# A change to a kernel

A Trainium2 kernel in Tile for eight cores. Each change is traced through the code before it is run; then its result is given, and at the end why.

## The inputs

From the reference program:

~~~python
kernel_name = 'mk_decoder_postln_d1_seqx_r8_e45917'
~~~

The reference program's inputs, by name, type and shape, before any split over the cores:

~~~text
x: bfloat16 [4, 256, 128]
ctx_1024: bfloat16 [4, 512, 128]
L0_attn_Wq: bfloat16 [128, 128]
L0_attn_bq: bfloat16 [128]
L0_attn_Wk: bfloat16 [128, 128]
L0_attn_bk: bfloat16 [128]
L0_attn_Wv: bfloat16 [128, 128]
L0_attn_bv: bfloat16 [128]
L0_attn_Wo: bfloat16 [128, 128]
L0_attn_bo: bfloat16 [128]
L0_xattn_Wq: bfloat16 [128, 128]
L0_xattn_bq: bfloat16 [128]
L0_xattn_Wk: bfloat16 [128, 128]
L0_xattn_bk: bfloat16 [128]
L0_xattn_Wv: bfloat16 [128, 128]
L0_xattn_bv: bfloat16 [128]
L0_ffn_Wr: bfloat16 [8, 128]
L0_ffn_br: bfloat16 [8]
L0_ffn_W1: bfloat16 [8, 512, 128]
L0_ffn_b1: bfloat16 [8, 512]
L0_ffn_W2: bfloat16 [8, 128, 512]
L0_ffn_b2: bfloat16 [8, 128]
~~~

## The kernel

This version passes the check below.

~~~python
import numpy as np
import ml_dtypes
import concourse.bass as bass
from concourse import mybir
BF = mybir.dt.bfloat16
F32 = mybir.dt.float32
U32 = mybir.dt.uint32
ALU = mybir.AluOpType
ACT = mybir.ActivationFunctionType
ET = mybir.EngineType
G8 = [list(range(8))]
AX = mybir.AxisListType
EPS = 1e-5
def input_shard_spec():
    batch = ("core_a", "core_b")
    every = ("core_a", "core_b", "hbm")
    return {
        "x": (batch, None, None),
        "ctx_1024": (batch, None, None),
        "L0_ffn_W1": (every, None, None),
        "L0_ffn_W2": (every, None, None),
        "L0_ffn_b1": (every, None),
    }
ISQ = float(1.0 / np.sqrt(8.0))
REPS = float(np.sqrt(128.0 * EPS))
R128 = float(np.sqrt(128.0))
LIM_LO = 1e-25
LIM_HI = 1e25
def _tables():
    eye = np.eye(128)
    cen = eye - 1.0 / 128
    drop = eye.copy()
    drop[:, 0] -= 1.0
    drop[0, :] = 0.0
    eps = np.full((128, 2), EPS)
    eps[:, 0] = np.asarray(eps[:, 0], dtype=ml_dtypes.bfloat16).astype(np.float64)
    eps[:, 1] = EPS - eps[:, 0]
    tab_b = np.concatenate([cen, drop, eps, np.ones((128, 1)), np.full((128, 1), -1.0 / 128)], axis=1)
    io = np.broadcast_to(np.arange(8, dtype=np.float64)[None, :], (128, 8))
    row = np.arange(128)
    m = np.zeros((128, 2, 192))
    for p in range(2):
        for cc in range(2):
            key = 2 * (64 * cc + row % 64) + row // 64
            i = np.arange(128) if cc == 0 else np.arange(64, 128)
            delta = (2 * i + p)[None, :] - key[:, None]
            lg = np.where(delta > 0, -0.25 * np.log(np.maximum(delta, 1).astype(np.float64)), 0.0)
            m[:, p, 128 * cc : 128 * cc + len(i)] = np.where(delta < 0, -1e30, lg / ISQ)
    tab_a = np.concatenate([io, m.reshape(128, 384)], axis=1)
    return tab_a.astype(ml_dtypes.bfloat16), tab_b.astype(ml_dtypes.bfloat16)
def kernel(tc, ins, outs):
    nc = tc.nc
    out = outs[0]
    tab_a, tab_b = _tables()
    tab_a_d = nc.inline_tensor(tab_a, name="tab_a")
    tab_b_d = nc.inline_tensor(tab_b, name="tab_b")
    mm = nc.tensor.matmul
    tp = nc.tensor.transpose
    dve = nc.vector
    act = nc.scalar
    pool = nc.gpsimd
    with (
        tc.tile_pool(name="sb", bufs=1) as sb,
        tc.tile_pool(name="ps", bufs=1, space=bass.MemoryType.PSUM) as ps,
        tc.manual_schedule(engines={ET.PE, ET.Activation, ET.DVE, ET.SP, ET.Pool}),
    ):
        def S(shape, dt, name):
            return sb.tile(shape, dt, name=name, tag=name)
        def big(name, shape=(128, 512), dt=F32):
            return ps.tile(list(shape), dt, name=name, tag="big", bufs=4)
        def misc(name, shape, dt=F32):
            return ps.tile(list(shape), dt, name=name, tag="misc", bufs=3)
        dum = ps.tile([128, 512], F32, name="dum", tag="dum", bufs=1)
        x = S([128, 2, 128], BF, "x")
        ta = S([128, 392], BF, "ta")
        hm = S([128, 4], F32, "hm")
        w1n = S([128, 4], BF, "w1n")
        onet = S([128, 128], BF, "onet")
        epst = S([128, 128], BF, "epst")
        tb = S([128, 260], BF, "tb")
        wq = S([128, 128], BF, "wq")
        wk = S([128, 128], BF, "wk")
        wv = S([128, 128], BF, "wv")
        wo = S([128, 128], BF, "wo")
        w1 = S([128, 4, 128], BF, "w1")
        w2 = S([128, 128, 4], BF, "w2")
        ctx = S([128, 4, 128], BF, "ctx")
        wqx = S([128, 128], BF, "wqx")
        wkx = S([128, 128], BF, "wkx")
        wvx = S([128, 128], BF, "wvx")
        wrp = S([128, 128], BF, "wrp")
        b1 = S([128, 4], BF, "b1")
        bq = S([128, 1], BF, "bq")
        bv = S([128, 1], BF, "bv")
        bo = S([128, 1], BF, "bo")
        bqx = S([128, 1], BF, "bqx")
        bkx = S([128, 1], BF, "bkx")
        bvx = S([128, 1], BF, "bvx")
        b2p = S([128, 128], BF, "b2p")
        brp = S([1, 9], BF, "brp")
        ident_t = S([128, 128], BF, "ident_t")
        ident = ident_t[:]
        wrs = S([128, 9], BF, "wrs")
        dmk = S([128, 1], F32, "dmk")
        wz = S([128, 512], BF, "wz")
        va = S([128, 2, 16, 9], BF, "va")
        pc1 = S([128, 16, 128], BF, "pc1")
        ohp = S([128, 128], BF, "ohp")
        col = lambda k: ins[k].rearrange("(p o) -> p o", o=1)
        row = lambda k: ins[k].rearrange("(o d) -> o d", o=1)
        ld = nc.sync.dma_start
        pl = pool.dma_start
        act.preload_act_table_set("natural_log_exp_and_others")
        with nc.allow_non_contiguous_dma(reason="bias columns"):
            ld(out=x[:], in_=ins["x"][0].rearrange("(p c) d -> p c d", c=2))
            pt = nc.tensor.partition_id() % 2
            pl(out=bq[:], in_=col("L0_attn_bq"))
            pl(out=b1[:], in_=ins["L0_ffn_b1"][0].rearrange("(p c) -> p c", c=4))
            pool.memset(ident, 0.0)
            pool.affine_select(
                out=ident, in_=ident, compare_op=ALU.not_equal, fill=1.0, base=0,
                pattern=[[-1, 128]], channel_multiplier=1,
            )
            dve.memset(wz[:], 0.0)
            dve.memset(brp[:], 0.0)
            dve.memset(brp[0:1, 8:9], 1.0)
            dve.memset(wrp[:], 0.0)
            dve.memset(b2p[:], 0.0)
            dve.memset(ohp[:], 0.0)
            dve.memset(onet[:], 1.0)
            dve.memset(wrs[:], 0.0)
            dve.memset(dmk[:], 1.0)
            dve.memset(dmk[0:1, :], 0.0)
            dve.memset(epst[:], EPS)
            dve.memset(va[:], 1.0)
            pv = dve.partition_id() % 2
            dve.memset(pc1[:, 0:8, 0:64], 0.0)
            dve.tensor_reduce(hm[:], ident.rearrange("p (j h e) -> p h j e", j=4, h=4), axis=AX.XY, op=ALU.add)
            ld(out=wq[:], in_=ins["L0_attn_Wq"][:, :])
            ld(out=wk[:], in_=ins["L0_attn_Wk"][:, :])
            ld(out=ta[:], in_=tab_a_d[:, :])
            ld(out=w1[:], in_=ins["L0_ffn_W1"][0].rearrange("(p c) d -> p c d", c=4))
            ld(out=wv[:], in_=ins["L0_attn_Wv"][:, :])
            ld(out=ctx[:], in_=ins["ctx_1024"][0].rearrange("(p c) d -> p c d", c=4))
            ld(out=wqx[:], in_=ins["L0_xattn_Wq"][:, :])
            ld(out=wkx[:], in_=ins["L0_xattn_Wk"][:, :])
            ld(out=w2[:], in_=ins["L0_ffn_W2"][0].rearrange("d (p c) -> d p c", c=4))
            ld(out=wvx[:], in_=ins["L0_xattn_Wv"][:, :])
            ld(out=tb[:], in_=tab_b_d[:, :])
            ld(out=wo[:], in_=ins["L0_attn_Wo"][:, :])
            ld(out=brp[0:1, 0:8], in_=row("L0_ffn_br"))
            ld(out=wrp[0:8, :], in_=ins["L0_ffn_Wr"][:, :])
            ld(out=bkx[:], in_=col("L0_xattn_bk"))
            ld(out=bvx[:], in_=col("L0_xattn_bv"))
            ld(out=b2p[0:8, :], in_=ins["L0_ffn_b2"][:, :])
            pl(out=bqx[:], in_=col("L0_xattn_bq"))
            pool.tensor_scalar(w1n[:], w1[:, :, 0], -1.0, None, op0=ALU.mult)
            pool.tensor_tensor(w1[:, :, 0], w1[:, :, 0], b1[:], op=ALU.add)
            pl(out=bv[:], in_=col("L0_attn_bv"))
            wqm = S([128, 128], BF, "wqm")
            pool.tensor_tensor(wqm[:], wqx[:], wqx[:, 0:1].to_broadcast([128, 128]), op=ALU.subtract)
            pool.tensor_copy(wqm[:, 0:1], bqx[:])
            pl(out=bo[:], in_=col("L0_attn_bo"))
        iota8 = ta[:, 0:8]
        msks = ta[:, 8:392].rearrange("p (v f) -> p v f", v=2)
        cen = tb[:, 0:128]
        drop = tb[:, 128:256]
        ones_l = tb[:, 258:259].to_broadcast([128, 128])
        eps_l = [tb[:, 256 + k : 257 + k].to_broadcast([128, 128]) for k in range(2)]
        nmean = tb[:, 259:260]
        def warm(n, cols=512):
            for _ in range(n):
                mm(dum[:, 0:cols], lhsT=wz[:, 0:128], rhs=wz[:, 0:cols], start=True, stop=True)
        warm(1)
        warm(2, 128)
        xT = S([128, 2, 2, 64], BF, "xT")
        xps = []
        for c in range(2):
            t = misc("xt_ps%d" % c, [128, 128], BF)
            tp(t[:], x[:, c, :], ident)
            xps.append(t)
        warm(4, 128)
        act.copy(xT[:, :, 0, :], xps[0][:].rearrange("p (k i) -> p k i", k=2))
        dve.tensor_copy(xT[:, :, 1, :], xps[1][:].rearrange("p (k i) -> p k i", k=2))
        q_ps = misc("q_ps", [128, 128])
        xq = xT[:, :, bass.ds(pt, 1), :].rearrange("p k c i -> p (k c) i")
        mm(q_ps[:], lhsT=wq[:], rhs=xq, start=True, stop=True)
        k_ps = misc("k_ps", [128, 256])
        mm(k_ps[:], lhsT=wk[:], rhs=xT[:].rearrange("p k c i -> p (k c i)"), start=True, stop=True)
        qm = S([128, 4, 128], BF, "qm")
        kT = S([128, 2, 128], BF, "kT")
        mk = S([128, 1, 192], BF, "mk")
        mx = S([128, 1, 128], BF, "mx")
        xo = S([128, 2, 1, 64], BF, "xo")
        bqf = S([128, 1], F32, "bqf")
        dve.tensor_copy(bqf[:], bq[:])
        act.copy(kT[:, 0, :], k_ps[:, 0:128])
        act.copy(kT[:, 1, :], k_ps[:, 128:256])
        for h in (0, 2):
            dve.scalar_tensor_tensor(
                qm[:, h : h + 2, :],
                q_ps[:].unsqueeze(1).to_broadcast([128, 2, 128]),
                bqf[:, 0:1],
                hm[:, h : h + 2].unsqueeze(2).to_broadcast([128, 2, 128]),
                op0=ALU.add,
                op1=ALU.mult,
            )
        dve.tensor_copy(mk[:], msks[:, bass.ds(pv, 1), :])
        dve.memset(pc1[:, 8:16, 0:64], 0.0)
        dve.tensor_copy(xo[:], xT[:, :, bass.ds(pv, 1), :])
        w1_ps = misc("w1_ps", [128, 4, 128])
        m1 = S([128, 4, 128], BF, "m1")
        m2 = S([128, 512], BF, "m2")
        we1 = S([128, 8, 512], BF, "we1")
        we2 = S([128, 8, 512], BF, "we2")
        def w1_prep(c):
            mm(w1_ps[:, c, :], lhsT=w1[:, c, :], rhs=ident, start=(c == 0), stop=False, skip_group_check=True)
            mm(w1_ps[:, c, :], lhsT=w1n[:, c : c + 1].to_broadcast([128, 128]), rhs=ident, start=False, stop=True, skip_group_check=True)
        warm(4, 128)
        hd = lambda j: slice(4 * j, 4 * j + 4)
        pc0 = S([128, 16, 128], BF, "pc0")
        s0 = [[big("s0_0", [128, 2, 128]), misc("s0_0b", [128, 2, 128])]] + [big("s0_%d" % j, [128, 4, 128]) for j in (1, 2, 3)]
        def sc0(j, t, h0, h1):
            mm(t[:], lhsT=kT[32 * j : 32 * j + 32, 0, :], rhs=qm[32 * j : 32 * j + 32, h0:h1, :], start=True, stop=True)
        def exp0(j):
            act.activation(pc0[:, hd(j), :], s0[j][:], ACT.Exp, scale=ISQ)
        def decay(j, eng=dve):
            eng.tensor_tensor(pc0[:, hd(j), :], pc0[:, hd(j), :], mx[:].to_broadcast([128, 4, 128]), op=ALU.mult)
        sc0(0, s0[0][0], 0, 2)
        sc0(0, s0[0][1], 2, 4)
        for j in (1, 2, 3):
            sc0(j, s0[j], 0, 4)
        for c in range(4):
            w1_prep(c)
        v_ps = misc("v_ps", [128, 2, 128])
        for cc in range(2):
            mm(v_ps[:, cc, :], lhsT=xT[:, cc, :, :].rearrange("p c i -> p (c i)"), rhs=wv[:], start=(cc == 0), stop=True, skip_group_check=True)
        for h in (0, 2):
            if h == 2:
                act.activation(mx[:], mk[:, :, 0:128], ACT.Exp, scale=ISQ)
            act.activation(pc0[:, h : h + 2, :], s0[0][h // 2][:], ACT.Exp, scale=ISQ)
        for j in range(1, 4):
            exp0(j)
        decay(0)
        dve.tensor_copy(m1[:], w1_ps[:])
        dve.tensor_copy(va[:, :, :, 0:8], v_ps[:].rearrange("p c (h e) -> p c h e", e=8))
        decay(1)
        s1 = [big("s1_%d" % j, [128, 4, 64]) for j in range(3)] + [misc("s1_3", [128, 4, 64])]
        def pre1(j):
            mm(s1[j][:], lhsT=ident, rhs=mk[:, :, 128:192].to_broadcast([128, 4, 64]), start=True, stop=False)
        def sc1(j):
            mm(s1[j][:], lhsT=kT[32 * j : 32 * j + 32, 1, :], rhs=qm[32 * j : 32 * j + 32, :, 64:128], start=False, stop=True)
        def exp1(j):
            act.activation(pc1[:, hd(j), 64:128], s1[j][:], ACT.Exp, scale=ISQ)
        ctw_ps = big("ctw_ps", [128, 640], BF)
        ctw = S([128, 640], BF, "ctw")
        cT = ctw[:, 0:512]
        wvT = ctw[:, 512:640]
        aux_ps = ps.tile([128, 144], F32, name="aux_ps", tag="dum", bufs=1)
        oA = misc("oA", [128, 12, 9])
        oB = misc("oB", [128, 4, 9])
        ob = lambda h: oA[:, h, :] if h < 12 else oB[:, h - 12, :]
        def av(j, cc):
            pc = pc0 if cc == 0 else pc1
            for h in range(4 * j, 4 * j + 4):
                mm(ob(h), lhsT=pc[:, h, :], rhs=va[:, cc, h, :], start=(cc == 0 and h in (0, 12)), stop=(cc == 1), skip_group_check=True)
        am = S([128, 128], BF, "am")
        gb = S([128, 1], F32, "gb")
        wrT = S([128, 8], BF, "wrT")
        mcol = S([128, 1], BF, "mcol")
        bof = S([128, 1], BF, "bof")
        rd = S([128, 16], F32, "rd")
        rng = S([128, 2, 16], F32, "rng")
        okc = S([128, 1], BF, "okc")
        flg = S([1, 1], mybir.dt.int32, "flg")
        on = S([128, 16, 8], BF, "on")
        wom = S([128, 1], F32, "wom")
        womb = S([128, 1], BF, "womb")
        mm(aux_ps[:, 0:128], lhsT=wkx[:], rhs=wqx[:], start=True, stop=True, skip_group_check=True)
        mm(aux_ps[:, 128:129], lhsT=wkx[:], rhs=bqx[:], start=False, stop=True, skip_group_check=True)
        pre1(0)
        pre1(1)
        sc1(0)
        sc1(1)
        decay(2, pool)
        pre1(3)
        pre1(2)
        sc1(2)
        sc1(3)
        mm(aux_ps[:, 130:131], lhsT=wvx[:], rhs=nmean, start=False, stop=True, skip_group_check=True)
        mm(aux_ps[:, 129:130], lhsT=wo[:], rhs=bv[:], start=False, stop=True, skip_group_check=True)
        av(0, 0)
        for c in range(4):
            tp(ctw_ps[:, 128 * c : 128 * c + 128], ctx[:, c, :], ident)
        tp(ctw_ps[:, 512:640], wvx[:], ident)
        av(1, 0)
        decay(3)
        for j in range(4):
            exp1(j)
        act.copy(ctw[:], ctw_ps[:])
        dve.tensor_reduce(wom[:], wo[:], axis=AX.X, op=ALU.add)
        dve.tensor_scalar(am[:], aux_ps[:, 0:128], aux_ps[:, 0:1], None, op0=ALU.subtract)
        dve.tensor_copy(am[:, 0:1], aux_ps[:, 128:129])
        av(0, 1)
        av(3, 0)
        av(1, 1)
        av(2, 0)
        av(2, 1)
        av(3, 1)
        w2_ps = big("w2_ps", [128, 4, 128])
        for c in range(4):
            mm(w2_ps[:, c, :], lhsT=w2[:, :, c], rhs=cen, start=(c == 0), stop=True, skip_group_check=True)
        mm(aux_ps[:, 132:140], lhsT=wrp[:], rhs=ident[:, 0:8], start=False, stop=True, skip_group_check=True)
        with tc.collective(replica_groups=G8, shared_outs=[we1[:], we2[:]], sems=2) as cc_:
            r1, r2 = cc_.sems
            i1 = cc_.remote_dma_broadcast_einops(we1[:], m1[:].rearrange("p c f -> p (c f)"), remote_sem=r1, repeat="R p f -> S p R f")
            dve.reciprocal(rd[:, 0:12], oA[:, :, 8])
            dve.reciprocal(rd[:, 12:16], oB[:, :, 8])
            dve.tensor_tensor(on[:, 0:12, :], oA[:, :, 0:8], rd[:, 0:12].unsqueeze(2).to_broadcast([128, 12, 8]), op=ALU.mult)
            dve.tensor_tensor(on[:, 12:16, :], oB[:, :, 0:8], rd[:, 12:16].unsqueeze(2).to_broadcast([128, 4, 8]), op=ALU.mult)
            dve.tensor_copy(mcol[:], aux_ps[:, 130:131])
            dve.tensor_tensor(bof[:], aux_ps[:, 129:130], bo[:], op=ALU.add)
            dve.tensor_scalar(womb[:], wom[:], -1.0 / 128, None, op0=ALU.mult)
            dve.tensor_scalar(rng[:, 0, :], rd[:], LIM_LO, None, op0=ALU.is_ge)
            gb_ps = big("gb_ps", [128, 1])
            mm(gb_ps[:], lhsT=wqm[:], rhs=bkx[:], start=True, stop=True)
            act.copy(gb[:], gb_ps[:])
            act.copy(m2[:], w2_ps[:].rearrange("p c f -> p (c f)"))
            i2 = cc_.remote_dma_broadcast_einops(we2[:], m2[:], remote_sem=r2, repeat="R p f -> S p R f")
            cc_.wait_inc(r1, i1, acquire=[we1[:]])
            cc_.wait_inc(r2, i2, acquire=[we2[:]])
        g_ps = big("g_ps", [128, 512])
        mm(g_ps[:], lhsT=am[:], rhs=cT, start=True, stop=True)
        g = S([128, 512], BF, "g")
        act.activation(g[:], g_ps[:], ACT.Identity, bias=gb[:, 0:1])
        vx = S([128, 4, 128], BF, "vx")
        vxp = [big("vx_ps%d" % h, [128, 2, 128]) for h in range(2)]
        def vxmm(k):
            t = vxp[k // 2][:, k % 2, :]
            ck = cT[:, 128 * k : 128 * k + 128]
            mm(t, lhsT=ck, rhs=wvT, start=(k % 2 == 0), stop=False, skip_group_check=True)
            mm(t, lhsT=ck, rhs=mcol[:, 0:1].to_broadcast([128, 128]), start=False, stop=False, skip_group_check=True)
            mm(t, lhsT=bvx[:, 0:1].to_broadcast([128, 128]), rhs=cen, start=False, stop=True, skip_group_check=True)
        vxmm(0)
        oT_ps = misc("oT_ps", [128, 128], BF)
        oT = S([128, 128], BF, "oT")
        tp(oT_ps[:], on[:].rearrange("p h e -> p (h e)"), ident)
        dve.tensor_copy(oT[:], oT_ps[:])
        vcT_ps = misc("vcT_ps", [128, 128])
        mm(vcT_ps[:], lhsT=cen, rhs=xo[:].rearrange("p k c i -> p (k c i)"), start=True, stop=False)
        mm(vcT_ps[:], lhsT=cen, rhs=bof[:, 0:1].to_broadcast([128, 128]), start=False, stop=False)
        ss1_ps = misc("ss1_ps", [128, 128])
        for k in range(2):
            mm(ss1_ps[:], lhsT=eps_l[k], rhs=onet[:], start=(k == 0), stop=False)
        vxmm(1)
        mm(vcT_ps[:], lhsT=womb[:, 0:1].to_broadcast([128, 128]), rhs=oT[:], start=False, stop=False)
        mm(vcT_ps[:], lhsT=wo[:], rhs=oT[:], start=False, stop=True)
        sq1 = S([128, 128], BF, "sq1")
        vtT = S([128, 128], BF, "vtT")
        act.activation(sq1[:], vcT_ps[:], ACT.Square)
        dve.tensor_copy(vx[:, 0:2, :], vxp[0][:])
        dve.tensor_copy(vtT[:], vcT_ps[:])
        dve.tensor_copy(wrT[:], aux_ps[:, 132:140])
        dve.tensor_copy(wrs[:, 0:8], aux_ps[:, 132:140])
        dve.tensor_copy(wrs[0:1, 0:9], brp[0:1, 0:9])
        dve.scalar_tensor_tensor(rng[:, 1, :], rd[:], LIM_HI, rng[:, 0, :], op0=ALU.is_le, op1=ALU.mult, accum_out=okc[:, 0:1])
        vxmm(2)
        mm(ss1_ps[:], lhsT=ones_l, rhs=sq1[:], start=False, stop=True)
        vxmm(3)
        act.activation(ss1_ps[0:1, :], ss1_ps[0:1, :], ACT.Ln, scale=1.0 / 128)
        act.activation(vtT[0:1, :], ss1_ps[0:1, :], ACT.Exp, scale=0.5)
        dve.tensor_copy(vx[:, 2:4, :], vxp[1][:])
        b2m = S([128, 2], F32, "b2m")
        b2c = S([128, 128], BF, "b2c")
        wu = ps.tile([128, 512], F32, name="wu_ps", tag="dum", bufs=1)
        def warm2(n):
            for _ in range(n):
                mm(wu[:, 0:128], lhsT=wz[:, 0:128], rhs=wz[:, 0:128], start=True, stop=True)
        ok_ps = misc("ok_ps", [128, 1])
        mm(ok_ps[:], lhsT=ones_l, rhs=okc[:], start=True, stop=True)
        dve.tensor_scalar(flg[:], ok_ps[0:1, :], 2047.5, None, op0=ALU.is_lt)
        warm2(1)
        z = S([128, 4, 128], BF, "z")
        for c in range(4):
            z_ps = big("z_ps%d" % c, [128, 128])
            mm(z_ps[:], lhsT=g[:, 128 * c : 128 * c + 128], rhs=vtT[:], start=True, stop=True)
            if c % 2 == 0:
                act.activation(z[:, c, :], z_ps[:], ACT.Relu)
            else:
                dve.tensor_scalar(z[:, c, :], z_ps[:], 0.0, None, op0=ALU.max)
        dve.tensor_reduce(b2m[:, 0:1], b2p[:], axis=AX.X, op=ALU.add)
        dve.tensor_scalar(b2m[:, 1:2], b2m[:, 0:1], -1.0 / 128, None, op0=ALU.mult)
        dve.tensor_scalar(b2c[:], b2p[:], b2m[:, 1:2], None, op0=ALU.add)
        uT_ps = misc("uT_ps", [128, 128])
        mm(uT_ps[:], lhsT=drop, rhs=vtT[:], start=True, stop=False)
        u_ps = misc("u_ps", [128, 137])
        mm(u_ps[:, 0:128], lhsT=vtT[:], rhs=drop, start=True, stop=False, skip_group_check=True)
        ss2_ps = misc("ss2_ps", [128, 128])
        for k in range(2):
            mm(ss2_ps[:], lhsT=eps_l[k], rhs=sq1[:], start=(k == 0), stop=False)
        mm(ss2_ps[:], lhsT=eps_l[0], rhs=epst[:], start=False, stop=False)
        warm2(1)
        for c in range(4):
            mm(uT_ps[:], lhsT=vx[:, c, :], rhs=z[:, c, :], start=False, stop=(c == 3))
        sq2 = S([128, 128], BF, "sq2")
        utT = S([128, 128], BF, "utT")
        utl = S([128, 128], BF, "utl")
        uth = S([128, 128], BF, "uth")
        act.activation(sq2[:], uT_ps[:], ACT.Square)
        act.activation(uth[:], uT_ps[:], ACT.Copy, scale=dmk[:, 0:1])
        dve.tensor_copy(utT[:], uT_ps[:])
        dve.tensor_tensor(utl[:], uT_ps[:], uth[:], op=ALU.subtract)
        for c in range(2):
            mm(u_ps[:, 0:128], lhsT=z[:, c, :], rhs=vx[:, c, :], start=False, stop=False, skip_group_check=True)
        warm2(2)
        mm(ss2_ps[:], lhsT=ones_l, rhs=sq2[:], start=False, stop=True)
        act.activation(ss2_ps[0:1, :], ss2_ps[0:1, :], ACT.Ln, scale=1.0 / 128)
        act.activation(utT[0:1, :], ss2_ps[0:1, :], ACT.Exp, scale=0.5)
        for c in range(2, 4):
            mm(u_ps[:, 0:128], lhsT=z[:, c, :], rhs=vx[:, c, :], start=False, stop=(c == 3), skip_group_check=True)
        warm2(3)
        lg_ps = u_ps[:, 128:137]
        mm(lg_ps[:, 0:8], lhsT=utl[:], rhs=wrT[:], start=False, stop=False, skip_group_check=True)
        mm(lg_ps, lhsT=utT[:], rhs=wrs[:], start=False, stop=True, skip_group_check=True)
        hs = [S([128, 4, 128], BF, "hs%d" % e) for e in range(8)]
        hp = [None] * 8
        for e in range(7):
            hp[e] = big("h_ps%d" % e, [128, 4, 128])
        hp7 = [big("h_ps7%d" % k, [128, 2, 128]) for k in range(2)]
        us = S([128, 128], F32, "us")
        s2c = S([128, 1], F32, "s2c")
        m8 = S([128, 8], F32, "m8")
        i8 = S([128, 8], U32, "i8")
        oh = S([128, 8], F32, "oh")
        ohb = S([128, 8], BF, "ohb")
        acc = S([128, 129], F32, "acc")
        accs = [S([128, 128], F32, "accA"), S([128, 128], F32, "accB")]
        ohT = S([128, 128], BF, "ohT")
        utm = S([128, 4, 128], BF, "utm")
        def hid(e):
            r = utT[:] if e < 4 else utm[:, e - 4, :]
            for c in range(4):
                mm(hp[e][:, c, :], lhsT=we1[:, e, 128 * c : 128 * c + 128], rhs=r, start=(c == 0), stop=True, skip_group_check=True)
        def yy(e, y=None, start=True, stop=True):
            if y is None:
                y = misc("y%d" % e, [128, 128])
            for c in range(4):
                mm(y[:], lhsT=hs[e][:, c, :], rhs=we2[:, e, 128 * c : 128 * c + 128], start=(start and c == 0), stop=(stop and c == 3))
            return y
        def comb(e, y, dst, prev):
            dve.scalar_tensor_tensor(dst, y[:], oh[:, e : e + 1], prev, op0=ALU.mult, op1=ALU.add)
        def relu_a(e):
            act.activation(hs[e][:], hp[e][:], ACT.Relu)
        def relu_d(e):
            dve.tensor_scalar(hs[e][:], hp[e][:], 0.0, None, op0=ALU.max)
        hid(0)
        dve.max(m8[:], lg_ps[:, 0:8])
        dve.max_index(i8[:], m8[:], lg_ps[:, 0:8])
        dve.tensor_copy(s2c[:], lg_ps[:, 8:9])
        idx = i8[:, 0:1].to_broadcast([128, 8])
        dve.tensor_tensor(ohb[:], iota8, idx, op=ALU.is_equal)
        dve.tensor_tensor(oh[:], iota8, idx, op=ALU.is_equal)
        pool.tensor_scalar(ohp[:, 0:8], oh[:], s2c[:, 0:1], None, op0=ALU.mult)
        dve.tensor_scalar(acc[:, 128:129], s2c[:], REPS, None, op0=ALU.mult)
        dve.tensor_copy(us[:], u_ps[:, 0:128])
        for e in range(3):
            relu_a(e)
            if e == 2:
                mk_ps = ps.tile([128, 4, 128], F32, name="mk_ps", tag="dum", bufs=1)
                for k in range(4):
                    mm(mk_ps[:, k, :], lhsT=ohb[:, 4 + k : 5 + k].to_broadcast([128, 128]), rhs=ident, start=(k == 0), stop=True, skip_group_check=True)
            hid(e + 1)
        relu_a(3)
        for k in (0, 2):
            dve.tensor_tensor(utm[:, k : k + 2, :], mk_ps[:, k : k + 2, :], utT[:].unsqueeze(1).to_broadcast([128, 2, 128]), op=ALU.mult)
        y0 = yy(0)
        comb(0, y0, accs[0][:], us[:])
        y1 = yy(1)
        dve.tensor_scalar(accs[1][:], y1[:], oh[:, 1:2], None, op0=ALU.mult)
        hid(4)
        relu_a(4)
        hid(5)
        y2 = yy(2)
        comb(2, y2, accs[0][:], accs[0][:])
        relu_d(5)
        hid(6)
        relu_a(6)
        redo_flag = nc.values_load(
            flg[0:1, 0:1],
            engines={ET.PE, ET.Activation, ET.DVE},
            skip_runtime_bounds_check_because="the flag is only compared with zero",
        )
        y3 = yy(3)
        oh_ps = ps.tile([128, 128], F32, name="oh_ps", tag="dum", bufs=1)
        mm(oh_ps[:], lhsT=ohp[:], rhs=ident, start=True, stop=True)
        act.copy(ohT[:], oh_ps[:])
        for c in range(4):
            mm(hp7[c // 2][:, c % 2, :], lhsT=we1[:, 7, 128 * c : 128 * c + 128], rhs=utm[:, 3, :], start=(c % 2 == 0), stop=True, skip_group_check=True)
        act.activation(hs[7][:, 0:2, :], hp7[0][:], ACT.Relu)
        dve.tensor_scalar(hs[7][:, 2:4, :], hp7[1][:], 0.0, None, op0=ALU.max)
        comb(3, y3, accs[1][:], accs[1][:])
        dve.tensor_tensor(accs[0][:], accs[0][:], accs[1][:], op=ALU.add)
        yl = yy(4, stop=False)
        yy(5, yl, start=False, stop=False)
        mm(yl[:], lhsT=ohT[:], rhs=b2c[:], start=False, stop=False)
        yy(6, yl, start=False, stop=False)
        yy(7, yl, start=False)
        dve.tensor_tensor(acc[:, 0:128], yl[:], accs[0][:], op=ALU.add)
        ss3 = S([128, 1], F32, "ss3")
        sqj = S([128, 129], F32, "sqj")
        sd = S([128, 2], F32, "sd")
        dve.scalar_tensor_tensor(sqj[:], acc[:], 1.0, acc[:], op0=ALU.mult, op1=ALU.mult, accum_out=ss3[:, 0:1])
        act.activation(sd[:, 1:2], ss3[:, 0:1], ACT.Ln)
        act.activation(sd[:, 0:1], sd[:, 1:2], ACT.Exp, scale=-0.5)
        fin = S([128, 128], BF, "fin")
        dve.tensor_scalar(fin[:], acc[:, 0:128], sd[:, 0:1], R128, op0=ALU.mult, op1=ALU.mult)
        with tc.If(redo_flag != 0):
            mk1 = S([128, 128], BF, "f_mk1")
            dve.memset(mk1[:, 0:64], -1e30)
            dve.tensor_copy(mk1[:, 64:128], mk[:, 0, 128:192])
            mks = [mk[:, 0, 0:128], mk1[:]]
            nones = S([128, 128], BF, "f_nones")
            dve.memset(nones[:], -1.0)
            mx16 = S([128, 16], F32, "f_max")
            mhi = S([128, 4, 128], BF, "f_mhi")
            mlo = S([128, 4, 128], BF, "f_mlo")
            mdg = S([128, 4, 128], F32, "f_mdg")
            fp0 = S([128, 16, 128], BF, "f_p0")
            fp1 = S([128, 16, 128], BF, "f_p1")
            fps = [fp0, fp1]
            for j in range(4):
                r = slice(32 * j, 32 * j + 32)
                for h in range(4):
                    t = big("f_s%d_%d" % (j, h), [128, 2, 128])
                    for c in range(2):
                        mm(t[:, c, :], lhsT=mks[c], rhs=ident, start=(c == 0), stop=False, skip_group_check=True)
                    for c in range(2):
                        mm(t[:, c, :], lhsT=qm[r, h, :], rhs=kT[r, c, :], start=False, stop=True, skip_group_check=True)
                    dve.tensor_reduce(mx16[:, 4 * j + h : 4 * j + h + 1], t[:], axis=AX.XY, op=ALU.max)
            for j in range(4):
                r = slice(32 * j, 32 * j + 32)
                for h in range(4):
                    dve.tensor_scalar(mdg[:, h, :], ident, mx16[:, 4 * j + h : 4 * j + h + 1], None, op0=ALU.mult)
                dve.tensor_copy(mhi[:], mdg[:])
                dve.tensor_tensor(mlo[:], mdg[:], mhi[:], op=ALU.subtract)
                for c in range(2):
                    t = big("f_e%d_%d" % (j, c), [128, 4, 128])
                    mm(t[:], lhsT=nones[:], rhs=mhi[:], start=True, stop=False)
                    mm(t[:], lhsT=nones[:], rhs=mlo[:], start=False, stop=False)
                    mm(t[:], lhsT=ident, rhs=mks[c].unsqueeze(1).to_broadcast([128, 4, 128]), start=False, stop=False)
                    mm(t[:], lhsT=kT[r, c, :], rhs=qm[r, :, :], start=False, stop=True)
                    act.activation(fps[c][:, hd(j), :], t[:], ACT.Exp, scale=ISQ)
            fo = misc("f_o", [128, 16, 9])
            for c in range(2):
                for h in range(16):
                    mm(fo[:, h, :], lhsT=fps[c][:, h, :], rhs=va[:, c, h, :], start=(c == 0 and h == 0), stop=(c == 1), skip_group_check=True)
            dve.reciprocal(rd[:], fo[:, :, 8])
            dve.tensor_tensor(on[:], fo[:, :, 0:8], rd[:].unsqueeze(2).to_broadcast([128, 16, 8]), op=ALU.mult)
            foT = misc("f_oT", [128, 128], BF)
            tp(foT[:], on[:].rearrange("p h e -> p (h e)"), ident)
            dve.tensor_copy(oT[:], foT[:])
            fvc = misc("f_vc", [128, 128])
            mm(fvc[:], lhsT=cen, rhs=xo[:].rearrange("p k c i -> p (k c i)"), start=True, stop=False)
            mm(fvc[:], lhsT=cen, rhs=bof[:, 0:1].to_broadcast([128, 128]), start=False, stop=False)
            mm(fvc[:], lhsT=womb[:, 0:1].to_broadcast([128, 128]), rhs=oT[:], start=False, stop=False)
            mm(fvc[:], lhsT=wo[:], rhs=oT[:], start=False, stop=True)
            fss = misc("f_ss1", [128, 128])
            act.activation(sq1[:], fvc[:], ACT.Square)
            dve.tensor_copy(vtT[:], fvc[:])
            for k in range(2):
                mm(fss[:], lhsT=eps_l[k], rhs=onet[:], start=(k == 0), stop=False)
            mm(fss[:], lhsT=ones_l, rhs=sq1[:], start=False, stop=True)
            act.activation(fss[0:1, :], fss[0:1, :], ACT.Ln, scale=1.0 / 128)
            act.activation(vtT[0:1, :], fss[0:1, :], ACT.Exp, scale=0.5)
            fz = big("f_z", [128, 4, 128])
            for c in range(4):
                mm(fz[:, c, :], lhsT=g[:, 128 * c : 128 * c + 128], rhs=vtT[:], start=(c == 0), stop=True, skip_group_check=True)
            act.activation(z[:], fz[:], ACT.Relu)
            fuT = misc("f_uT", [128, 128])
            fu = misc("f_u", [128, 137])
            mm(fuT[:], lhsT=drop, rhs=vtT[:], start=True, stop=False)
            for c in range(4):
                mm(fuT[:], lhsT=vx[:, c, :], rhs=z[:, c, :], start=False, stop=(c == 3))
            mm(fu[:, 0:128], lhsT=vtT[:], rhs=drop, start=True, stop=False, skip_group_check=True)
            for c in range(4):
                mm(fu[:, 0:128], lhsT=z[:, c, :], rhs=vx[:, c, :], start=False, stop=(c == 3), skip_group_check=True)
            act.activation(sq2[:], fuT[:], ACT.Square)
            dve.tensor_copy(utT[:], fuT[:])
            dve.tensor_scalar(uth[:], fuT[:], dmk[:, 0:1], None, op0=ALU.mult)
            dve.tensor_tensor(utl[:], fuT[:], uth[:], op=ALU.subtract)
            fss2 = misc("f_ss2", [128, 128])
            for k in range(2):
                mm(fss2[:], lhsT=eps_l[k], rhs=sq1[:], start=(k == 0), stop=False)
            mm(fss2[:], lhsT=eps_l[0], rhs=epst[:], start=False, stop=False)
            mm(fss2[:], lhsT=ones_l, rhs=sq2[:], start=False, stop=True)
            act.activation(fss2[0:1, :], fss2[0:1, :], ACT.Ln, scale=1.0 / 128)
            act.activation(utT[0:1, :], fss2[0:1, :], ACT.Exp, scale=0.5)
            mm(fu[:, 128:136], lhsT=utl[:], rhs=wrT[:], start=False, stop=False, skip_group_check=True)
            mm(fu[:, 128:137], lhsT=utT[:], rhs=wrs[:], start=False, stop=True, skip_group_check=True)
            dve.max(m8[:], fu[:, 128:136])
            dve.max_index(i8[:], m8[:], fu[:, 128:136])
            dve.tensor_copy(s2c[:], fu[:, 136:137])
            dve.tensor_copy(accs[0][:], fu[:, 0:128])
            dve.tensor_tensor(oh[:], iota8, idx, op=ALU.is_equal)
            dve.tensor_scalar(ohp[:, 0:8], oh[:], s2c[:, 0:1], None, op0=ALU.mult)
            dve.tensor_scalar(acc[:, 128:129], s2c[:], REPS, None, op0=ALU.mult)
            foh = misc("f_oh", [128, 128])
            mm(foh[:], lhsT=ohp[:], rhs=ident, start=True, stop=True)
            dve.tensor_copy(ohT[:], foh[:])
            fb2 = misc("f_b2", [128, 128])
            mm(fb2[:], lhsT=ohT[:], rhs=b2c[:], start=True, stop=True)
            dve.tensor_tensor(accs[0][:], fb2[:], accs[0][:], op=ALU.add)
            for e in range(8):
                fh = big("f_h%d" % e, [128, 4, 128])
                for c in range(4):
                    mm(fh[:, c, :], lhsT=we1[:, e, 128 * c : 128 * c + 128], rhs=utT[:], start=(c == 0), stop=True, skip_group_check=True)
                act.activation(hs[e][:], fh[:], ACT.Relu)
                comb(e, yy(e, misc("f_y%d" % e, [128, 128])), accs[0][:], accs[0][:])
            dve.tensor_copy(acc[:, 0:128], accs[0][:])
            dve.scalar_tensor_tensor(sqj[:], acc[:], 1.0, acc[:], op0=ALU.mult, op1=ALU.mult, accum_out=ss3[:, 0:1])
            act.activation(sd[:, 1:2], ss3[:, 0:1], ACT.Ln)
            act.activation(sd[:, 0:1], sd[:, 1:2], ACT.Exp, scale=-0.5)
            dve.tensor_scalar(fin[:], acc[:, 0:128], sd[:, 0:1], R128, op0=ALU.mult, op1=ALU.mult)
        og = S([128, 8, 128], BF, "og")
        with tc.collective(replica_groups=G8, shared_outs=[og[:]], sems=2) as cc_:
            incs = []
            for k in range(2):
                r = slice(64 * k, 64 * k + 64)
                incs.append(cc_.remote_dma_broadcast_einops(og[r, :, :], fin[r, :], remote_sem=cc_.sems[k], repeat="R p f -> S p R f"))
            for k in range(2):
                cc_.wait_inc(cc_.sems[k], incs[k], acquire=[og[64 * k : 64 * k + 64, :, :]])
        ov = out.rearrange("b (i p) d -> i b (p d)", p=2)
        gv = og[:].rearrange("i (b p) d -> i b (p d)", p=2)
        nc.sync.dma_start(out=ov, in_=gv)
~~~

## The check

Each version is built for the chip and then run in the instruction-level simulator with its race detector on. The run must end, and the outputs must be finite and agree with the reference within bounds. A version can fail by a data race, a semaphore race, a deadlock, NaN or inf, wrong values, a read of memory that it has not written, or a refusal by the build. The simulator fills memory that was never written with NaN and refuses most reads of bytes that still belong to an earlier tile. Tile gives a tile its slot at its first write; tiles of one tag take their slots in the order in which the code first writes them, while other ready work may be reordered; a deadlock over slots is found when the kernel is built. The race detector takes semaphore waits and drains, with what follows from them, as order. Queue order serves between TensorE's matmuls and transposes, except in the row-tile case below; on another engine it does not order a compute instruction's write after an earlier compute instruction's read, whatever the distance. It also counts as data races, when nothing orders them, two engines on one PSUM bank and 32-partition quadrant, reads included; two matmuls from different row tiles of one tiling mode into one bank and quadrant; and two Pool instructions in which different Q7 cores both read or both write the same 16 partitions, the cores being counted from each operand's start partition. A wait on an engine's compute instruction covers its earlier compute instructions. Most reads of SBUF or PSUM bytes last written under another tensor's name are refused, padding included.

## Change 1, to the kernel above

~~~diff
--- before.py
+++ after.py
@@ -148,10 +148,11 @@
             ld(out=wvx[:], in_=ins["L0_xattn_Wv"][:, :])
             ld(out=tb[:], in_=tab_b_d[:, :])
             ld(out=wo[:], in_=ins["L0_attn_Wo"][:, :])
+            ld(out=bkx[:], in_=col("L0_xattn_bk"))
+            ld(out=bvx[:], in_=col("L0_xattn_bv"))
+            ld(out=bo[:], in_=col("L0_attn_bo"))
             ld(out=brp[0:1, 0:8], in_=row("L0_ffn_br"))
             ld(out=wrp[0:8, :], in_=ins["L0_ffn_Wr"][:, :])
-            ld(out=bkx[:], in_=col("L0_xattn_bk"))
-            ld(out=bvx[:], in_=col("L0_xattn_bv"))
             ld(out=b2p[0:8, :], in_=ins["L0_ffn_b2"][:, :])
             pl(out=bqx[:], in_=col("L0_xattn_bq"))
             pool.tensor_scalar(w1n[:], w1[:, :, 0], -1.0, None, op0=ALU.mult)
@@ -160,7 +161,6 @@
             wqm = S([128, 128], BF, "wqm")
             pool.tensor_tensor(wqm[:], wqx[:], wqx[:, 0:1].to_broadcast([128, 128]), op=ALU.subtract)
             pool.tensor_copy(wqm[:, 0:1], bqx[:])
-            pl(out=bo[:], in_=col("L0_attn_bo"))
         iota8 = ta[:, 0:8]
         msks = ta[:, 8:392].rearrange("p (v f) -> p v f", v=2)
         cen = tb[:, 0:128]
@@ -208,6 +208,7 @@
         dve.tensor_copy(mk[:], msks[:, bass.ds(pv, 1), :])
         dve.memset(pc1[:, 8:16, 0:64], 0.0)
         dve.tensor_copy(xo[:], xT[:, :, bass.ds(pv, 1), :])
+        s0b = misc("s0_0b", [128, 2, 128])
         w1_ps = misc("w1_ps", [128, 4, 128])
         m1 = S([128, 4, 128], BF, "m1")
         m2 = S([128, 512], BF, "m2")
@@ -219,7 +220,7 @@
         warm(4, 128)
         hd = lambda j: slice(4 * j, 4 * j + 4)
         pc0 = S([128, 16, 128], BF, "pc0")
-        s0 = [[big("s0_0", [128, 2, 128]), misc("s0_0b", [128, 2, 128])]] + [big("s0_%d" % j, [128, 4, 128]) for j in (1, 2, 3)]
+        s0 = [[big("s0_0", [128, 2, 128]), s0b]] + [big("s0_%d" % j, [128, 4, 128]) for j in (1, 2, 3)]
         def sc0(j, t, h0, h1):
             mm(t[:], lhsT=kT[32 * j : 32 * j + 32, 0, :], rhs=qm[32 * j : 32 * j + 32, h0:h1, :], start=True, stop=True)
         def exp0(j):
@@ -245,14 +246,14 @@
         dve.tensor_copy(m1[:], w1_ps[:])
         dve.tensor_copy(va[:, :, :, 0:8], v_ps[:].rearrange("p c (h e) -> p c h e", e=8))
         decay(1)
-        s1 = [big("s1_%d" % j, [128, 4, 64]) for j in range(3)] + [misc("s1_3", [128, 4, 64])]
+        s1 = [big("s1_%d" % j, [128, 4, 64]) for j in range(4)]
         def pre1(j):
             mm(s1[j][:], lhsT=ident, rhs=mk[:, :, 128:192].to_broadcast([128, 4, 64]), start=True, stop=False)
         def sc1(j):
             mm(s1[j][:], lhsT=kT[32 * j : 32 * j + 32, 1, :], rhs=qm[32 * j : 32 * j + 32, :, 64:128], start=False, stop=True)
         def exp1(j):
             act.activation(pc1[:, hd(j), 64:128], s1[j][:], ACT.Exp, scale=ISQ)
-        ctw_ps = big("ctw_ps", [128, 640], BF)
+        ctw_ps = misc("ctw_ps", [128, 640], BF)
         ctw = S([128, 640], BF, "ctw")
         cT = ctw[:, 0:512]
         wvT = ctw[:, 512:640]
@@ -279,20 +280,20 @@
         mm(aux_ps[:, 0:128], lhsT=wkx[:], rhs=wqx[:], start=True, stop=True, skip_group_check=True)
         mm(aux_ps[:, 128:129], lhsT=wkx[:], rhs=bqx[:], start=False, stop=True, skip_group_check=True)
         pre1(0)
+        for c in range(4):
+            tp(ctw_ps[:, 128 * c : 128 * c + 128], ctx[:, c, :], ident)
         pre1(1)
         sc1(0)
         sc1(1)
         decay(2, pool)
-        pre1(3)
         pre1(2)
         sc1(2)
+        tp(ctw_ps[:, 512:640], wvx[:], ident)
+        mm(aux_ps[:, 130:131], lhsT=wvx[:], rhs=nmean, start=False, stop=True, skip_group_check=True)
+        pre1(3)
         sc1(3)
-        mm(aux_ps[:, 130:131], lhsT=wvx[:], rhs=nmean, start=False, stop=True, skip_group_check=True)
+        av(0, 0)
         mm(aux_ps[:, 129:130], lhsT=wo[:], rhs=bv[:], start=False, stop=True, skip_group_check=True)
-        av(0, 0)
-        for c in range(4):
-            tp(ctw_ps[:, 128 * c : 128 * c + 128], ctx[:, c, :], ident)
-        tp(ctw_ps[:, 512:640], wvx[:], ident)
         av(1, 0)
         decay(3)
         for j in range(4):
@@ -301,16 +302,17 @@
         dve.tensor_reduce(wom[:], wo[:], axis=AX.X, op=ALU.add)
         dve.tensor_scalar(am[:], aux_ps[:, 0:128], aux_ps[:, 0:1], None, op0=ALU.subtract)
         dve.tensor_copy(am[:, 0:1], aux_ps[:, 128:129])
+        w2_ps = big("w2_ps", [128, 4, 128])
+        gb_ps = big("gb_ps", [128, 1])
         av(0, 1)
+        av(1, 1)
+        mm(gb_ps[:], lhsT=wqm[:], rhs=bkx[:], start=True, stop=True)
         av(3, 0)
-        av(1, 1)
         av(2, 0)
         av(2, 1)
         av(3, 1)
-        w2_ps = big("w2_ps", [128, 4, 128])
         for c in range(4):
             mm(w2_ps[:, c, :], lhsT=w2[:, :, c], rhs=cen, start=(c == 0), stop=True, skip_group_check=True)
-        mm(aux_ps[:, 132:140], lhsT=wrp[:], rhs=ident[:, 0:8], start=False, stop=True, skip_group_check=True)
         with tc.collective(replica_groups=G8, shared_outs=[we1[:], we2[:]], sems=2) as cc_:
             r1, r2 = cc_.sems
             i1 = cc_.remote_dma_broadcast_einops(we1[:], m1[:].rearrange("p c f -> p (c f)"), remote_sem=r1, repeat="R p f -> S p R f")
@@ -322,8 +324,6 @@
             dve.tensor_tensor(bof[:], aux_ps[:, 129:130], bo[:], op=ALU.add)
             dve.tensor_scalar(womb[:], wom[:], -1.0 / 128, None, op0=ALU.mult)
             dve.tensor_scalar(rng[:, 0, :], rd[:], LIM_LO, None, op0=ALU.is_ge)
-            gb_ps = big("gb_ps", [128, 1])
-            mm(gb_ps[:], lhsT=wqm[:], rhs=bkx[:], start=True, stop=True)
             act.copy(gb[:], gb_ps[:])
             act.copy(m2[:], w2_ps[:].rearrange("p c f -> p (c f)"))
             i2 = cc_.remote_dma_broadcast_einops(we2[:], m2[:], remote_sem=r2, repeat="R p f -> S p R f")
@@ -341,7 +341,6 @@
             mm(t, lhsT=ck, rhs=wvT, start=(k % 2 == 0), stop=False, skip_group_check=True)
             mm(t, lhsT=ck, rhs=mcol[:, 0:1].to_broadcast([128, 128]), start=False, stop=False, skip_group_check=True)
             mm(t, lhsT=bvx[:, 0:1].to_broadcast([128, 128]), rhs=cen, start=False, stop=True, skip_group_check=True)
-        vxmm(0)
         oT_ps = misc("oT_ps", [128, 128], BF)
         oT = S([128, 128], BF, "oT")
         tp(oT_ps[:], on[:].rearrange("p h e -> p (h e)"), ident)
@@ -352,9 +351,11 @@
         ss1_ps = misc("ss1_ps", [128, 128])
         for k in range(2):
             mm(ss1_ps[:], lhsT=eps_l[k], rhs=onet[:], start=(k == 0), stop=False)
-        vxmm(1)
+        vxmm(0)
         mm(vcT_ps[:], lhsT=womb[:, 0:1].to_broadcast([128, 128]), rhs=oT[:], start=False, stop=False)
         mm(vcT_ps[:], lhsT=wo[:], rhs=oT[:], start=False, stop=True)
+        vxmm(1)
+        mm(aux_ps[:, 132:140], lhsT=wrp[:], rhs=ident[:, 0:8], start=False, stop=True, skip_group_check=True)
         sq1 = S([128, 128], BF, "sq1")
         vtT = S([128, 128], BF, "vtT")
         act.activation(sq1[:], vcT_ps[:], ACT.Square)
@@ -364,8 +365,8 @@
         dve.tensor_copy(wrs[:, 0:8], aux_ps[:, 132:140])
         dve.tensor_copy(wrs[0:1, 0:9], brp[0:1, 0:9])
         dve.scalar_tensor_tensor(rng[:, 1, :], rd[:], LIM_HI, rng[:, 0, :], op0=ALU.is_le, op1=ALU.mult, accum_out=okc[:, 0:1])
+        mm(ss1_ps[:], lhsT=ones_l, rhs=sq1[:], start=False, stop=True)
         vxmm(2)
-        mm(ss1_ps[:], lhsT=ones_l, rhs=sq1[:], start=False, stop=True)
         vxmm(3)
         act.activation(ss1_ps[0:1, :], ss1_ps[0:1, :], ACT.Ln, scale=1.0 / 128)
         act.activation(vtT[0:1, :], ss1_ps[0:1, :], ACT.Exp, scale=0.5)
@@ -625,10 +626,11 @@
         with tc.collective(replica_groups=G8, shared_outs=[og[:]], sems=2) as cc_:
             incs = []
             for k in range(2):
-                r = slice(64 * k, 64 * k + 64)
+                r = slice(0, 72) if k == 0 else slice(72, 128)
                 incs.append(cc_.remote_dma_broadcast_einops(og[r, :, :], fin[r, :], remote_sem=cc_.sems[k], repeat="R p f -> S p R f"))
             for k in range(2):
-                cc_.wait_inc(cc_.sems[k], incs[k], acquire=[og[64 * k : 64 * k + 64, :, :]])
+                cc_.wait_inc(cc_.sems[k], incs[k], acquire=[og[0:72, :, :] if k == 0 else og[72:128, :, :]])
         ov = out.rearrange("b (i p) d -> i b (p d)", p=2)
         gv = og[:].rearrange("i (b p) d -> i b (p d)", p=2)
-        nc.sync.dma_start(out=ov, in_=gv)
+        nc.sync.dma_start(out=ov[0:72], in_=gv[0:72])
+        pool.dma_start(out=ov[72:128], in_=gv[72:128])
~~~

### Trace

1. Hunks in diff order.
   - Loads: `bkx`, `bvx` move ahead of `brp`, `wrp` on SP. `bo` moves from the Pool queue to SP.
   - `s0b = misc("s0_0b", ...)` is declared before `w1_ps`.
   - `s1_3` goes from tag misc to big; `ctw_ps` goes from big to misc.
   - PE order: context transposes go between `pre1(0)` and `pre1(1)`, the `wvx` transpose after `sc1(2)`, `pre1(3)` after that, and `av(0, 0)` after `sc1(3)`.
   - `w2_ps`, `gb_ps` are declared before `av(0, 1)`. The `gb_ps` matmul moves after `av(1, 1)`, and `av(3, 0)` follows it. The aux 132:140 matmul moves after `vxmm(1)`.
   - `vxmm(0)`, `vxmm(1)`, `vxmm(2)` each move later.
   - The last broadcast splits at partition 72, and the store splits between SP and Pool.

2. Loads. `bo` is read only by `dve.tensor_tensor(bof[:], aux_ps[:, 129:130], bo[:], ...)`, far later; Tile's dependency follows the tile, not the queue. The load is a plain bf16 copy, legal on SP, and still inside `allow_non_contiguous_dma`. `brp` and `wrp` loads still follow their DVE memsets in the code, so those writes keep their dependency. No load waits on late compute, so SP's new order cannot stall.

3. Misc slots, by first write. `xt_ps0`, `xt_ps1`, `q_ps` take slots 0, 1, 2; `k_ps` follows a copy of an xt tile. Then `s0_0b`, `w1_ps`, `v_ps` are written in that order. Does the earlier `tile()` call for `s0b` matter? No: the slot comes at `sc0(0, s0[0][1], 2, 4)`, still ahead of `w1_prep`. Next is `ctw_ps`, needing one of those three back. `s0_0b` is released by the h=2 Exp, which needs only `sc0` work already queued on PE. `oA` at `av(0, 0)` and `oB` at `av(3, 0)` then need `w1_ps` and `v_ps` back, released by the DVE copies to `m1` and `va`. Those copies stand after `decay(0)`, which needs ACT's pc0 and mx. No PE instruction behind the waiting one feeds any of these, so there is no cycle.

4. Later misc tiles: `oT_ps`, `vcT_ps`, `ss1_ps` need `ctw_ps`, `oA`, `oB` back. The releases are `act.copy(ctw[:], ctw_ps[:])` and the DVE reciprocals and multiplies into `on`. DVE reaches these from av results already issued. The count of three matches the old sequence with `s1_3` in place of `ctw_ps`. `ctw_ps` is 640 × 2 = 1280 bytes, within a 2 KiB bank.

5. Big slots. `s0_0`..`s0_3` hold all four. `s1_0`, `s1_1`, `s1_2`, `s1_3` are first written in that order and need the Exps of `s0_0` to `s0_3`, all before `exp1` on ACT and all fed by earlier `sc0`. Next first write is `gb_ps`, ahead of `w2_ps` despite the declarations. `gb_ps` waits for some `exp1`, and all `sc1` precede it on PE. Then `w2_ps`, `g_ps` and `vx_ps0` take the other three. `vx_ps1` at `vxmm(2)` needs `act.copy(gb[:], gb_ps[:])` or a later release; ACT reaches that copy without any matmul behind `vxmm(2)`. No deadlock appears.

6. Row tiles. `sc1(3)` runs with K=32 at row 96 and now lands in a big bank. Can it share a bank with another row tile unsynchronised? Any preceding `s0` tile there was read by an Exp before the slot was freed, and `pre1(3)` waits for that release. Between `pre1` and `sc1`, Tile's own tracking and the full-array `pre1` are the same pairing for every j. The semaphore through ACT closes the cross-tile case.

7. Accumulation bits. The transposes clear bits over their bank; they write only `ctw_ps`'s bank, while the open `s1_0` group is in another. `oA`: `av(0, 0)` starts at h=0; `av(1, 0)`, then `av(0, 1)`, `av(1, 1)`, later `av(2, 0)`, `av(2, 1)`. Each head's cc=0 precedes its cc=1, and heads 4 to 11 find clear bits. `oB`: `av(3, 0)` starts at h=12, and `av(3, 1)` is last. Each sum is right.

8. aux bank. The matmul at 132:140 has `start=False`. The Trainium skill's PSUM page says a matmul without the flag overwrites where the bit is clear; the first aux matmul cleared the bank and nothing wrote 132:140 since. Is the bank still aux's? `wu` has the same tag dum but is first written in `warm2(1)`, after the `wrT` and `wrs` reads. DVE reads of columns 0 to 130 now precede this PE write; Tile serialises same-bank engine pairs within a tensor. The readers at 132:140 come after it in code. Ordered.

9. `gb_ps` inputs: `wqm` is written by Pool before `decay(2, pool)`, and `bkx` by SP. Both are complete by dependency. `gb_ps` is read by ACT after. Moving the matmul out of the collective block removes no wait that the printed lines show.

10. vx order. `vxmm(0)` starts `vx_ps0`'s bank; `vxmm(1)` adds in columns with clear bits; `vxmm(2)` starts `vx_ps1`. The interleaved `vcT_ps` and `ss1_ps` groups are in other banks. `mcol` comes from DVE before. DVE's `vx[:, 0:2]` copy stands before the `vtT` copy and waits for `vxmm(1)`, which waits for neither `vtT` nor `sq1`. The `ss1_ps` matmul waits for ACT's Square of `vcT_ps`, already finished on PE's side. No cycle.

11. Ending. Rows 0:72 and 72:128 tile the 128 partitions without overlap. Semaphore 0 covers the first part and semaphore 1 the second, with `incs[k]` and the `acquire` slice matching. The SP store reads `gv[0:72]`, acquired by wait 0; Pool's reads `gv[72:128]`, acquired by wait 1. `ov` has shape [128, 4, 256] from i, b, (p d), and the slices match at 72 × 4 × 256 and 56 × 4 × 256. DRAM regions are disjoint. Is 72 a legal start? The operands are DMA ones with dim 0 as partition, and the skill gives no 32-partition start rule for DMA. On the spray, its DMA page takes a divisor up to 16, so 72 and 56 need not be multiples of 16. Whether the remote-broadcast helper restricts partition counts is in lines not printed. The Pool store is a plain copy, legal on SWDGE.

12. Weighing. No slot cycle, wrong bit state or unordered read was found. The riskiest new access is Pool's store of `gv[72:128]`, closed by `acquire=[... og[72:128, :, :]]` on semaphore 1. Remaining doubt is the uneven split inside the helper. The forecast is a pass.

Verdict before the run: it passes the check (chance of passing: 80 in 100).

### Result

The version passed the check.

## Why change 1 passed

A near version read memory that it had not written, or went out of bounds:

~~~text
concourse.bass_interp.WorkerFailure: Worker process crashed during simulation: 1 (exit code 1), 2 (exit code 1), 3 (exit code 1), 4 (exit code 1), 5 (exit code 1), 6 (exit code 1), 7 (exit code 1), 8 (exit code 1)
Worker 1 raised RuntimeError: Attempt to read data for psum tensor vx_ps0_370 (id: 24) accessed memory that's potentially conflicting with
- s1_3_264 (line 70, id: 16)
(The other workers' errors are in this exception's `raised`, and on stderr.)
~~~

From that version to this one:

~~~diff
--- before.py
+++ after.py
@@ -355,4 +355,6 @@
         mm(vcT_ps[:], lhsT=womb[:, 0:1].to_broadcast([128, 128]), rhs=oT[:], start=False, stop=False)
         mm(vcT_ps[:], lhsT=wo[:], rhs=oT[:], start=False, stop=True)
+        vxmm(1)
+        mm(aux_ps[:, 132:140], lhsT=wrp[:], rhs=ident[:, 0:8], start=False, stop=True, skip_group_check=True)
         sq1 = S([128, 128], BF, "sq1")
         vtT = S([128, 128], BF, "vtT")
@@ -364,6 +366,4 @@
         dve.tensor_copy(wrs[0:1, 0:9], brp[0:1, 0:9])
         dve.scalar_tensor_tensor(rng[:, 1, :], rd[:], LIM_HI, rng[:, 0, :], op0=ALU.is_le, op1=ALU.mult, accum_out=okc[:, 0:1])
-        mm(aux_ps[:, 132:140], lhsT=wrp[:], rhs=ident[:, 0:8], start=False, stop=True, skip_group_check=True)
-        vxmm(1)
         mm(ss1_ps[:], lhsT=ones_l, rhs=sq1[:], start=False, stop=True)
         vxmm(2)
~~~

The easiest break is `dve.tensor_copy(vx[:, 0:2, :], vxp[0][:])`, which reads both halves of `vx_ps0`. `vxmm(0)` writes only `vxp[0][:, 0, :]`; `vxmm(1)` writes `vxp[0][:, 1, :]`. The change moves both later, and `vxmm(1)` still stands before that copy in the code, so Tile's tracking gives the copy a dependency on it.

The near version placed `vxmm(1)` after the copy. Tile then has no earlier write of the second half to wait for, and the slot was last used by `s1_3`. The message names this pair: a read of `vx_ps0` conflicting with `s1_3`. The deciding rule, from the check, is that most reads of bytes last written under another tensor's name are refused.

The same edit also moved the matmul into `aux_ps[:, 132:140]` ahead of its readers, `dve.tensor_copy(wrT[:], aux_ps[:, 132:140])` and the copy into `wrs[:, 0:8]`. In the near version they would have read columns that no aux matmul had written, in the slot where `dum` stood; that failure comes later on DVE and no run shows it.

The passing order costs no cycle: `vxmm(1)` needs only `cT`, `wvT`, `mcol`, `bvx` and `cen`, all produced without `vx`.

On a chip. No chip run of this version is shown, and a pass in the simulator leaves that open.

The trace in hindsight. The forecast was right. Step 10 decided it, with "waits for vxmm(1)"; step 8 closed the aux read with "The readers at 132:140 come after it in code". Neither asked what a later `vxmm(1)` would do, and step 12 named the Pool store as riskiest instead. Step 5's slot order agrees with the message, which puts `vx_ps0` on bytes of `s1_3`. Step 11 left the 72/56 split to helper lines not printed; the pass settles it for build and simulator only. The absence of a slot deadlock in steps 3 to 5 is likewise settled by the build.

To carry over. When matmuls that fill parts of one PSUM tile are moved later, check that each part's write still stands in the code before the first read of the whole tile, since Tile orders a read only after writes already traced.
